# A change to a kernel

A Trainium2 kernel in Tile. Each change is traced through the code before it is run; then its result is given, and at the end why.

## The inputs

From the reference program:

~~~python
kernel_name = 'mk_decoder_postln_d2_seqx_r8_83b1b7'
~~~

The reference program's inputs, by name, type and shape:

~~~text
x: float32 [8, 128, 512]
ctx_4096: float32 [8, 128, 512]
L0_attn_Wq: float32 [512, 512]
L0_attn_bq: float32 [512]
L0_attn_Wk: float32 [512, 512]
L0_attn_bk: float32 [512]
L0_attn_Wv: float32 [512, 512]
L0_attn_bv: float32 [512]
L0_attn_Wo: float32 [512, 512]
L0_attn_bo: float32 [512]
L0_ffn_base_W: float32 [512, 512]
L0_ffn_gate_W: float32 [28, 512]
L0_ffn_lora_A: float32 [28, 8, 512]
L0_ffn_lora_B: float32 [28, 512, 8]
L1_attn_Wqkv: float32 [1536, 512]
L1_attn_q_ln_w: float32 [512]
L1_attn_q_ln_b: float32 [512]
L1_attn_k_ln_w: float32 [512]
L1_attn_k_ln_b: float32 [512]
L1_attn_Wout: float32 [512, 512]
L1_xattn_Wq: float32 [1536, 512]
L1_xattn_Wk: float32 [384, 512]
L1_xattn_Wv: float32 [384, 512]
L1_xattn_Wo: float32 [512, 1536]
L1_ffn_A: float32 [8, 16, 512]
L1_ffn_B: float32 [8, 512, 16]
L1_ffn_Wr: float32 [8, 512]
L1_ffn_br: float32 [8]
~~~

## The kernel

This version passes the check below.

~~~python
import math
from contextlib import ExitStack
import numpy as np
import concourse.bass as bass
import concourse.tile as tile
from concourse import mybir
from concourse.masks import make_identity
from concourse._compat import with_exitstack
F32 = mybir.dt.float32
AF = mybir.ActivationFunctionType
ALU = mybir.AluOpType
AX = mybir.AxisListType
PSUM = bass.MemoryType.PSUM
P = 128
B, S, D = 8, 128, 512
NC = D // P
H, HD = 32, 16
E0, R0 = 28, 8
XH, KV, XD = 16, 4, 96
G = XH // KV
H1, R1 = 8, 16
TOPK = int(2 * math.log(S))
EPS = 1e-5
SCALE = 1.0 / math.sqrt(HD)
BIG = -1e30
C_CAUSAL, C_HEAD = 0, P
N_MASK = P + 2
T_A, T_I, T_W, T_V, T_J = 0, P, 5 * P, 7 * P, 9 * P
N_DFT = 11 * P
def bc(ap, shape):
    return ap.to_broadcast(shape)
@with_exitstack
def decoder(ctx: ExitStack, tc: tile.TileContext, a: dict, out: bass.AP):
    nc = tc.nc
    glob = ctx.enter_context(tc.tile_pool(name="glob", bufs=1))
    xp = ctx.enter_context(tc.tile_pool(name="xp", bufs=10))
    wp = ctx.enter_context(tc.tile_pool(name="wp", bufs=8))
    sm = ctx.enter_context(tc.tile_pool(name="sm", bufs=4))
    ps1 = ctx.enter_context(tc.tile_pool(name="ps1", bufs=4, space=PSUM))
    ps2 = ctx.enter_context(tc.tile_pool(name="ps2", bufs=2, space=PSUM))
    def stage(name, bufs, side=None):
        return tc.tile_pool(name=name, bufs=bufs, side=side, reuse_waits="tile")
    def bank(name):
        return ps1.tile([P, 512], F32, tag="ps1", name=name)
    def banks(name):
        return ps2.tile([P, 2, 512], F32, tag="ps2", name=name)
    def weight(key):
        src = a[key]
        t = wp.tile([P, 2048], F32, tag="w", name=f"w_{key}")
        n = src.shape[1]
        nc.sync.dma_start(t[:, :n], src)
        return t
    def weight4(key):
        return weight(key).rearrange("p (c o) -> p c o", c=NC)
    ident = glob.tile([P, P], F32, tag="ident", name="ident")
    make_identity(nc, ident)
    neghalf = glob.tile([P, 1], F32, tag="neghalf", name="neghalf")
    nc.gpsimd.memset(neghalf, -0.5)
    masks = glob.tile([P, N_MASK], F32, tag="masks", name="masks")
    vecs = glob.tile([P, 2, NC], F32, tag="vecs", name="vecs")
    wf1 = glob.tile([P, NC * (H1 + H1 * R1) + D], F32, tag="wf1", name="wf1")
    one = glob.tile([1, P], F32, tag="one", name="one")
    nc.gpsimd.memset(one, 1.0)
    br = glob.tile([1, H1 + H1 * R1], F32, tag="br", name="br")
    nc.gpsimd.memset(br, 0.0)
    causal = masks[:, C_CAUSAL : C_CAUSAL + P]
    pair = masks[:, C_HEAD : C_HEAD + 2]
    def mm_acc(ps, pairs):
        n = len(pairs)
        for i, (l, r) in enumerate(pairs):
            nc.tensor.matmul(ps, lhsT=l, rhs=r, start=(i == 0), stop=(i == n - 1))
    def normalize(dst, src, name):
        st = sm.tile([P, 6], F32, tag="bnst", name=f"st_{name}")
        nc.vector.bn_stats(st, src)
        mv = sm.tile([P, 2], F32, tag="bnmv", name=f"mv_{name}")
        nc.vector.bn_aggr(mv, st)
        ve = sm.tile([P, 1], F32, tag="ve", name=f"ve_{name}")
        nc.vector.tensor_scalar(ve, mv[:, 1:2], EPS, None, ALU.add)
        rs = sm.tile([P, 1], F32, tag="rs", name=f"rs_{name}")
        nc.gpsimd.tensor_tensor(rs, ve, neghalf, ALU.pow)
        nc.vector.tensor_scalar(dst, src, mv[:, 0:1], rs, ALU.subtract, ALU.mult)
    def add_norm(x_old, ps, name):
        r = xp.tile([P, D], F32, tag="x", name=f"x_{name}")
        nc.vector.tensor_tensor(r, ps, x_old, ALU.add)
        normalize(r, r, name)
        return r
    def transposed(src, n, width, dst, name, engines):
        for i0 in range(0, n, 4):
            k = min(4, n - i0)
            pt = bank(f"pt_{name}_{i0}")
            for i in range(k):
                nc.tensor.transpose(
                    pt[:width, i * P : (i + 1) * P],
                    src[:, (i0 + i) * width : (i0 + i + 1) * width],
                    ident,
                )
            o = dst[:, i0 : i0 + k, :]
            s = pt[:width, : k * P].rearrange("w (k t) -> w k t", k=k)
            if engines[(i0 // 4) % len(engines)] == "v":
                nc.vector.tensor_copy(o, s)
            else:
                nc.scalar.copy(o, s)
    def padded(v):
        return v[:, :, 0:3:2, :]
    class Heads16:
        def __init__(self, pool, units, bias, o_dst, name):
            self.pool, self.units, self.o_dst, self.name = pool, units, o_dst, name
            s = [banks(f"s_{name}_{i}") for i in range(2)]
            for u, (qT, kbd, _) in enumerate(units):
                for r in range(4):
                    rows = slice(32 * r, 32 * r + 32)
                    nc.tensor.matmul(
                        s[r // 2][:, r % 2, u * 256 : (u + 1) * 256],
                        lhsT=qT[rows, :], rhs=kbd[rows], start=True, stop=True,
                    )
            self.e = pool.tile([P, 16, P], F32, tag="e", name=f"e_{name}", bufs=2)
            self.m = sm.tile([P, 16], F32, tag="m", name=f"m_{name}")
            self.su = sm.tile([P, 16], F32, tag="su_a", name=f"su_{name}")
            for i in range(2):
                h = slice(8 * i, 8 * i + 8)
                bias(self.e[:, h, :], s[i], 2 * i)
                nc.vector.tensor_reduce(self.m[:, h], self.e[:, h, :], AX.X, ALU.max, negate=True)
        def exps(self, half):
            for i in range(8 * half, 8 * half + 8):
                nc.scalar.activation(
                    self.e[:, i, :], self.e[:, i, :], AF.Exp,
                    bias=self.m[:, i : i + 1], accum_out=self.su[:, i : i + 1],
                )
            if half:
                rc = sm.tile([P, 16], F32, tag="rc", name=f"rc_{self.name}")
                nc.vector.reciprocal(rc, self.su)
                self.rb = self.pool.tile([P, 2, 8, HD], F32, tag="rb", name=f"rb_{self.name}", bufs=1)
                nc.gpsimd.tensor_copy(
                    self.rb.rearrange("p u (r x) d -> p u r x d", r=4),
                    bc(rc.rearrange("p (r u x) -> p u r x", r=4, u=2).unsqueeze(4), [P, 2, 4, 2, HD]),
                )
        def turn(self):
            self.pT = self.pool.tile([P, 16, P], F32, tag="pT", name=f"pT_{self.name}", bufs=1)
            for i in range(2):
                pt = banks(f"pt_{self.name}_{i}").rearrange("p r (x q) -> p (r x) q", q=P)
                for k in range(8):
                    nc.tensor.transpose(pt[:, k, :], self.e[:, 8 * i + k, :], ident)
                (nc.scalar.copy if i else nc.vector.tensor_copy)(self.pT[:, 8 * i : 8 * i + 8, :], pt)
            pr = bank(f"pr_{self.name}")
            for u in range(2):
                nc.tensor.transpose(pr[:, u * P : (u + 1) * P], self.rb[:, u].rearrange("p h d -> p (h d)"), ident)
            self.rT = self.pool.tile([P, 2, P], F32, tag="rT", name=f"rT_{self.name}", bufs=1)
            nc.scalar.copy(self.rT, pr[:, : 2 * P].rearrange("p (u q) -> p u q", u=2))
        def out(self):
            o = bank(f"o_{self.name}")
            for u, (_, _, v) in enumerate(self.units):
                v = v() if callable(v) else v
                for x in range(2):
                    for r in range(4):
                        nc.tensor.matmul(
                            o[32 * r : 32 * r + 32, u * P : (u + 1) * P],
                            lhsT=v[:, 48 * r + 16 * x : 48 * r + 16 * x + 32],
                            rhs=self.pT[:, 4 * r + 2 * u + x, :], start=(x == 0), stop=(x == 1),
                        )
            nc.vector.tensor_tensor(self.o_dst, o[:, : 2 * P].rearrange("p (u q) -> p u q", u=2), self.rT, ALU.mult)
    xs = [None] * B
    autos = ctx.enter_context(ExitStack())
    cp = autos.enter_context(stage("c0", 1, side="right"))
    attn = ctx.enter_context(ExitStack())
    ap = attn.enter_context(stage("a0", 2))
    bqkv = ap.tile([P, 2, D], F32, tag="bqkv", name="bqkv", bufs=1)
    bq4 = ap.tile([P, NC], F32, tag="bq4", name="bq4", bufs=1)
    dft = cp.tile([P, N_DFT], F32, tag="dft", name="dft")
    cts = [None] * B
    def by_columns(key):
        t = wp.tile([P, NC, NC, P], F32, tag="w", name=f"w_{key}")
        return t, [lambda f=f: nc.sync.dma_start(t[:, f], a[key][:, f]) for f in range(NC)]
    def tokens(p, parts=1):
        t = ap.tile([P, NC, 2 * P], F32, tag="xT", name=f"xT0_{p}")
        for i in range(0, NC, NC // parts):
            nc.sync.dma_start(t[:, i : i + NC // parts], a["xT"][:, p, i : i + NC // parts])
        return t
    def context(p):
        for b in (2 * p, 2 * p + 1):
            cts[b] = cp.tile([P, D], F32, tag="ct", name=f"ct_{b}", bufs=4)
            nc.sync.dma_start(cts[b], a["ctx"][b])
    wq, wq_parts = by_columns("L0_Wq")
    wk, wk_parts = by_columns("L0_Wk")
    wq_parts[0]()
    xts = [tokens(0, 2)]
    nc.sync.dma_start(vecs, a["vecs"])
    wk_parts[0]()
    nc.sync.dma_start(masks, a["masks"])
    wv = weight4("L0_Wv")
    nc.sync.dma_start(bqkv, a["L0_bvo"].partition_broadcast(P))
    for f in range(1, NC):
        wq_parts[f]()
        wk_parts[f]()
    xts.append(tokens(1))
    wo = weight4("L0_Wo")
    for b in range(B):
        xs[b] = xp.tile([P, D], F32, tag="x", name=f"x_in_{b}")
        nc.sync.dma_start(xs[b], a["x"][b])
    nc.sync.dma_start(dft, a["dft"])
    for p in range(2):
        context(p)
    wbase = weight4("F0_base")
    wlora = weight("F0_lora")
    w1q = weight4("L1_Wq")
    w1k = weight4("L1_Wk")
    nc.sync.dma_start(wf1, a["F1"])
    nc.sync.dma_start(br[:, :H1], a["F1_br"].unsqueeze(0))
    vs = {}
    def values(p, j):
        v = ap.tile([P, H // 2, 3, HD], F32, tag="v", name=f"v0_{p}_{j}", bufs=3)
        nc.gpsimd.memset(v[:, :, 1, :], 0.0)
        vs[p, j] = v
        pv = bank(f"pv0_{p}_{j}")
        mm_acc(pv, [(xts[p][:, c, j * P : (j + 1) * P], wv[:, c, :]) for c in range(NC)])
        by_head = lambda t: t.rearrange("p (a x d) -> p a x d", x=2, d=HD)
        nc.vector.tensor_tensor(padded(v), by_head(pv), by_head(bqkv[:, 0, :]), ALU.add)
    def queries_keys(p, f):
        pqk = bank(f"pqk0_{p}_{f}")
        mm_acc(pqk[:, : 2 * P], [(wq[:, f, c, :], xts[p][:, c, :]) for c in range(NC)])
        qT = ap.tile([P, 2 * P], F32, tag="qT", name=f"qT0_{p}_{f}")
        nc.scalar.activation(qT, pqk[:, : 2 * P], AF.Identity, bias=bq4[:, f : f + 1], scale=SCALE)
        mm_acc(pqk[:, 2 * P :], [(wk[:, f, c, :], xts[p][:, c, :]) for c in range(NC)])
        kbd = ap.tile([P, 2, 2 * P], F32, tag="kbd", name=f"kbd0_{p}_{f}")
        nc.vector.scalar_tensor_tensor(
            kbd,
            bc(pqk[:, 2 * P :].unsqueeze(1), [P, 2, 2 * P]),
            vecs[:, 1, f : f + 1],
            bc(pair.unsqueeze(2), [P, 2, 2 * P]),
            ALU.add,
            ALU.mult,
        )
        return qT, kbd
    def causal_bias(e, s, r0):
        nc.vector.tensor_tensor(
            e, s.rearrange("p r (x k) -> p (r x) k", k=P), bc(causal.unsqueeze(1), [P, 8, P]), ALU.add
        )
    def projection(b, oT):
        po = bank(f"po0_{b}")
        mm_acc(po, [(oT[:, b % 2, c, :], wo[:, c, :]) for c in range(NC)])
        nc.gpsimd.tensor_tensor(xs[b], xs[b], bqkv[:, 1, :], ALU.add)
        xs[b] = add_norm(xs[b], po, f"a0_{b}")
    def swapped(t):
        return t[:, 1:3, :]
    class Correlated:
        def __init__(self, p):
            self.p, self.bs, self.ex, self.ri = p, (2 * p, 2 * p + 1), [None] * 2, [None] * 2
        def spectra(self):
            ps = {}
            for n, src in (("a", xs), ("b", cts)):
                ps[n] = banks(f"p{n}_{self.p}")
                for i in range(2):
                    for h, b in enumerate(self.bs):
                        nc.tensor.matmul(
                            ps[n][64 * h : 64 * h + 64, i, :],
                            lhsT=dft[:, T_A + 64 * i : T_A + 64 * i + 64], rhs=src[b], start=True, stop=True,
                        )
                if n == "a":
                    xa = cp.tile([P, 3, D], F32, tag="sp", name=f"xa_{self.p}", bufs=2)
                    nc.scalar.copy(xa[:, 0:2, :], ps[n])
                    nc.scalar.copy(xa[:, 2, :], ps[n][:, 0, :])
            self.pr = [cp.tile([P, 2, D], F32, tag="prod", name=f"pr_{self.p}_{i}", bufs=3) for i in range(2)]
            nc.vector.tensor_tensor(self.pr[0], ps["b"], xa[:, 0:2, :], ALU.mult)
            nc.vector.tensor_tensor(self.pr[1], ps["b"], swapped(xa), ALU.mult)
        def correlate(self):
            pc = banks(f"pc_{self.p}")
            for i in range(NC):
                cols = slice(i * P, (i + 1) * P)
                for n in range(4):
                    for h in range(2):
                        rows = slice(64 * h, 64 * h + 64)
                        nc.tensor.matmul(
                            pc[:, h, cols], lhsT=self.pr[n // 2][rows, n % 2, cols],
                            rhs=dft[rows, T_I + n * P : T_I + (n + 1) * P], start=(n == 0), stop=(n == 3),
                        )
            self.co = cp.tile([P, 2, NC, P], F32, tag="co", name=f"co_{self.p}")
            nc.scalar.copy(self.co.rearrange("p h c t -> p h (c t)"), pc)
        def chosen(self, h):
            b, co = self.bs[h], self.co[:, h]
            top = sm.tile([P, NC, 8], F32, tag="top", name=f"top_{b}")
            nxt = sm.tile([P, NC, 8], F32, tag="nxt", name=f"nxt_{b}")
            wk1 = cp.tile([P, NC, P], F32, tag="wk1", name=f"wk1_{b}")
            wk2 = cp.tile([P, NC, P], F32, tag="wk2", name=f"wk2_{b}")
            for i in range(NC):
                nc.vector.max(top[:, i, :], co[:, i, :])
                nc.vector.match_replace(wk1[:, i, :], top[:, i, :], co[:, i, :], BIG)
                nc.vector.max(nxt[:, i, :], wk1[:, i, :])
            nc.vector.memset(nxt[:, :, TOPK - 8 :], BIG)
            for i in range(NC):
                nc.vector.match_replace(wk2[:, i, :], nxt[:, i, :], wk1[:, i, :], BIG)
            ex = cp.tile([P, NC, P], F32, tag="ex", name=f"ex_{b}", bufs=2)
            nc.gpsimd.tensor_tensor(ex, co, bc(top[:, :, 0:1], [P, NC, P]), ALU.subtract)
            nc.scalar.activation(ex, ex, AF.Exp)
            nc.vector.scalar_tensor_tensor(ex, wk2, BIG, ex, ALU.is_equal, ALU.mult)
            su = sm.tile([P, NC], F32, tag="su", name=f"su_{b}")
            nc.vector.tensor_reduce(su, ex, AX.X, ALU.add)
            rc = sm.tile([P, NC], F32, tag="rcw", name=f"rcw_{b}")
            nc.vector.reciprocal(rc, su)
            nc.gpsimd.tensor_tensor(ex, ex, bc(rc.unsqueeze(2), [P, NC, P]), ALU.mult)
            self.ex[h] = ex
        def shifted(self, h):
            b = self.bs[h]
            wT = cp.tile([P, NC, P], F32, tag="wT", name=f"wT_{b}")
            transposed(self.ex[h].rearrange("p c t -> p (c t)"), NC, P, wT, f"wT_{b}", "a")
            pv = banks(f"pvf_{b}")
            pw = banks(f"pw_{b}")
            for i in range(2):
                nc.tensor.matmul(
                    pv[:, i, :], lhsT=dft[:, T_V + i * P : T_V + (i + 1) * P], rhs=cts[b], start=True, stop=True
                )
            for i in range(2):
                nc.tensor.matmul(
                    pw[:, i, :], lhsT=dft[:, T_W + i * P : T_W + (i + 1) * P],
                    rhs=wT.rearrange("p c t -> p (c t)"), start=True, stop=True,
                )
            wf = cp.tile([P, 3, D], F32, tag="sp", name=f"wf_{b}", bufs=2)
            nc.scalar.copy(wf[:, 0:2, :], pw)
            nc.scalar.copy(wf[:, 2, :], pw[:, 0, :])
            vw = [cp.tile([P, 2, D], F32, tag="prod", name=f"vw_{b}_{i}", bufs=3) for i in range(2)]
            nc.vector.tensor_tensor(vw[0], pv, wf[:, 0:2, :], ALU.mult)
            nc.gpsimd.tensor_tensor(vw[0][:, 0, :], vw[0][:, 0, :], vw[0][:, 1, :], ALU.add)
            nc.vector.tensor_tensor(vw[1], pv, swapped(wf), ALU.mult)
            nc.gpsimd.tensor_tensor(vw[1][:, 0, :], vw[1][:, 1, :], vw[1][:, 0, :], ALU.subtract)
            self.ri[h] = [t[:, 0, :] for t in vw]
        def done(self, h):
            b = self.bs[h]
            po = bank(f"poc_{b}")
            mm_acc(po, [(dft[:, T_J + i * P : T_J + (i + 1) * P], self.ri[h][i]) for i in range(2)])
            xs[b] = add_norm(xs[b], po, f"c0_{b}")
        def pieces(self):
            return [
                self.spectra, None,
                self.correlate, lambda: self.chosen(0),
                lambda: self.shifted(0), lambda: self.chosen(1),
                lambda: self.done(0), lambda: self.shifted(1),
                lambda: self.done(1),
            ]
    nc.vector.tensor_scalar(bq4, vecs[:, 0, :], SCALE, None, ALU.mult)
    NP = B // 2
    steps = [(p, f) for p in range(NP) for f in range(NC)]
    begun = 2 * NC
    autos_of = [Correlated(p) for p in range(NP)]
    beside = {}
    for p in range(2):
        for i, piece in enumerate(autos_of[p].pieces()):
            if piece:
                beside.setdefault((begun + NC * p + i // 2, i % 2), []).append(piece)
    def auto(n, place):
        for piece in beside.pop((n, place), []):
            piece()
    oTs = []
    turned = prev = None
    qk = queries_keys(0, 0)
    for n, (p, f) in enumerate(steps):
        if f == 0:
            oTs.append(ap.tile([P, 2, NC, P], F32, tag="oT", name=f"oT0_{p}"))
        qT, kbd = qk
        units = []
        for j in range(2):
            toks = slice(j * P, (j + 1) * P)
            units.append((qT[:, toks], kbd[:, :, toks], lambda p=p, f=f, j=j: vs[p, j].rearrange("p a x d -> p (a x d)")[:, f * 192 : (f + 1) * 192]))
        now = Heads16(ap, units, causal_bias, oTs[p][:, :, f, :], f"a0_{p}_{f}")
        now.exps(0)
        if turned:
            turned.out()
        if n + 1 < len(steps):
            qk = queries_keys(*steps[n + 1])
        if prev:
            prev.turn()
        auto(n, 0)
        now.exps(1)
        if f < 2:
            values(p, f)
        if p and 0 < f < 3:
            projection(2 * p - 3 + f, oTs[p - 1])
        if f == 1 and p and p + 1 < NP:
            xts.append(tokens(p + 1))
        auto(n, 1)
        if n == begun + NC:
            context(2)
        turned, prev = prev, now
    assert set(beside) <= {(len(steps), 0)}
    turned.out()
    prev.turn()
    autos_of[1].done(1)
    autos_of[2].spectra()
    context(3)
    prev.out()
    autos_of[2].correlate()
    for j in range(2):
        projection(B - 2 + j, oTs[NP - 1])
    attn.close()
    w1v = weight4("L1_Wv")
    w1o = weight4("L1_Wo")
    xw = {k: weight(f"X_{k}") for k in ("k", "v")}
    layer = ctx.enter_context(ExitStack())
    fp = layer.enter_context(stage("f0", 2))
    kp = layer.enter_context(stage("a1k", 1))
    qp = layer.enter_context(stage("a1q", 2))
    NG = E0 + E0 * R0
    HG = E0 * R0 // 2
    wga = wlora[:, : NC * NG].rearrange("p (c o) -> p c o", c=NC)
    wlb = wlora[:HG, NC * NG : NC * NG + 2 * D].rearrange("p (j o) -> p j o", j=2)
    lgs = [fp.tile([P, E0 + 6], F32, tag=f"lg{i}", name=f"lg_{i}", bufs=1) for i in range(3)]
    twos = [fp.tile([P, 8], F32, tag=f"two{i}", name=f"two_{i}", bufs=1) for i in range(3)]
    for i in range(3):
        nc.gpsimd.memset(lgs[i][:, E0:], BIG)
        nc.gpsimd.memset(twos[i][:, 2:8], BIG)
    fp_tokens = {}
    def turned_for_experts(b):
        fp_tokens[b] = fp.tile([P, NC, P], F32, tag="xT", name=f"xTf0_{b}", bufs=3)
        transposed(xs[b], NC, P, fp_tokens[b], f"xTf0_{b}", "a")
    def routed(b):
        xT = fp_tokens.pop(b)
        pg = bank(f"pg_{b}")
        mm_acc(pg[:, :NG], [(xT[:, c, :], wga[:, c, :]) for c in range(NC)])
        lg, two = lgs[b % 3], twos[b % 3]
        nc.scalar.copy(lg[:, :E0], pg[:, :E0])
        top = sm.tile([P, 8], F32, tag="topg", name=f"topg_{b}")
        nc.vector.max(top, lg)
        nc.vector.tensor_copy(two[:, 0:2], top[:, 0:2])
        lr = fp.tile([P, E0 + 6], F32, tag="lr", name=f"lr_{b}")
        nc.vector.match_replace(lr, two, lg, BIG)
        gx = fp.tile([P, E0], F32, tag="gx", name=f"gx_{b}")
        nc.vector.tensor_scalar(gx, lg[:, :E0], top[:, 0:1], None, ALU.subtract)
        nc.scalar.activation(gx, gx, AF.Exp)
        nc.vector.scalar_tensor_tensor(gx, lr[:, :E0], BIG, gx, ALU.is_equal, ALU.mult)
        su = sm.tile([P, 1], F32, tag="sug", name=f"sug_{b}")
        nc.vector.tensor_reduce(su, gx, AX.X, ALU.add)
        rc = sm.tile([P, 1], F32, tag="rcg", name=f"rcg_{b}")
        nc.vector.reciprocal(rc, su)
        nc.vector.tensor_scalar(gx, gx, rc, 16.0 / R0, ALU.mult, ALU.mult)
        hs = fp.tile([P, E0, R0], F32, tag="hs", name=f"hs_{b}")
        nc.vector.tensor_tensor(
            hs, pg[:, E0:NG].rearrange("p (e r) -> p e r", e=E0), bc(gx.unsqueeze(2), [P, E0, R0]), ALU.mult
        )
        return xT, hs
    def expert_sum(b, xT, hs):
        hT = fp.tile([HG, 2, P], F32, tag="hT", name=f"hT_{b}")
        transposed(hs.rearrange("p e r -> p (e r)"), 2, HG, hT, f"hT_{b}", "a")
        po = bank(f"pof0_{b}")
        mm_acc(
            po,
            [(xT[:, c, :], wbase[:, c, :]) for c in range(NC)] + [(hT[:, j, :], wlb[:, j, :]) for j in range(2)],
        )
        xs[b] = add_norm(xs[b], po, f"f0_{b}")
    alibi = kp.tile([P, H, P], F32, tag="alibi", name="alibi")
    nc.sync.dma_start(alibi, a["alibi"])
    lnv = kp.tile([P, 4, D], F32, tag="lnv", name="lnv")
    nc.sync.dma_start(lnv, a["L1_ln"].partition_broadcast(P))
    nc.gpsimd.tensor_scalar(lnv[:, 0:2, :], lnv[:, 0:2, :], SCALE, None, ALU.mult)
    def turned_tokens(b):
        xT = qp.tile([P, NC, P], F32, tag="xT", name=f"xTa1_{b}")
        transposed(xs[b], NC, P, xT, f"xTa1_{b}", "a")
        return xT
    def normed(i, b, xT):
        n, w = (("q", w1q), ("k", w1k))[i]
        pq = bank(f"p{n}1_{b}")
        mm_acc(pq, [(xT[:, c, :], w[:, c, :]) for c in range(NC)])
        q = qp.tile([P, D], F32, tag=n, name=f"{n}1_{b}")
        nc.vector.tensor_scalar(q, pq, 8.0, -8.0, ALU.min, ALU.max)
        normalize(q, q, f"{n}1_{b}")
        nc.gpsimd.tensor_tensor(q, q, lnv[:, 2 * i, :], ALU.mult)
        nc.gpsimd.tensor_tensor(q, q, lnv[:, 2 * i + 1, :], ALU.add)
        return q
    def values(b, xT):
        pv = bank(f"pv1_{b}")
        mm_acc(pv, [(xT[:, c, :], w1v[:, c, :]) for c in range(NC)])
        v = qp.tile([P, H // 2, 3, HD], F32, tag="v", name=f"v1_{b}")
        nc.gpsimd.memset(v[:, :, 1, :], 0.0)
        nc.vector.tensor_scalar(padded(v), pv.rearrange("p (a x d) -> p a x d", x=2, d=HD), 8.0, -8.0, ALU.min, ALU.max)
        return v.rearrange("p a x d -> p (a x d)")
    def turned_both(b, q, k):
        qT = ap.tile([P, NC, P], F32, tag="qT", name=f"qT1_{b}")
        transposed(q, NC, P, qT, f"qT1_{b}", "a")
        pt = bank(f"pTk1_{b}")
        for c in range(NC):
            nc.tensor.transpose(pt[:, c * P : (c + 1) * P], k[:, c * P : (c + 1) * P], ident)
        kbd = ap.tile([P, 2, D], F32, tag="kbd", name=f"kbd1_{b}")
        nc.vector.tensor_tensor(kbd, bc(pt.unsqueeze(1), [P, 2, D]), bc(pair.unsqueeze(2), [P, 2, D]), ALU.mult)
        return qT, kbd
    def projection(b, oT):
        po = bank(f"po1_{b}")
        mm_acc(po, [(oT[:, c, :], w1o[:, c, :]) for c in range(NC)])
        xs[b] = add_norm(xs[b], po, f"a1_{b}")
    def alibi_bias(f):
        def bias(e, s, r0):
            heads = alibi[:, 8 * f : 8 * f + 16, :].rearrange("p (u r x) k -> p r u (x k)", u=2, r=4)
            nc.vector.tensor_tensor(
                e.rearrange("p (r u x) k -> p r u (x k)", r=2, u=2),
                s.rearrange("p r (u y) -> p r u y", u=2),
                heads[:, r0 : r0 + 2],
                ALU.add,
            )
        return bias
    routes = {}
    def route(b):
        routes[b] = routed(b)
    def expert(b):
        expert_sum(b, *routes[b])
    T, R, E = turned_for_experts, route, expert
    third, fourth = autos_of[2:]
    T(0)
    third.chosen(0)
    R(0)
    T(1)
    R(1)
    third.shifted(0)
    third.chosen(1)
    E(0)
    T(2)
    third.done(0)
    R(2)
    third.shifted(1)
    fourth.spectra()
    E(1)
    T(3)
    third.done(1)
    fourth.correlate()
    R(3)
    fourth.chosen(0)
    E(2)
    T(4)
    R(4)
    fourth.shifted(0)
    fourth.chosen(1)
    E(3)
    T(5)
    xT = turned_tokens(0)
    fourth.done(0)
    R(5)
    E(4)
    fourth.shifted(1)
    raw = [normed(i, 0, xT) for i in range(2)]
    E(5)
    T(6)
    R(6)
    fourth.done(1)
    autos.close()
    ap = layer.enter_context(stage("a1", 2))
    v = values(0, xT)
    xT = turned_tokens(1)
    qk = turned_both(0, *raw)
    E(6)
    T(7)
    R(7)
    NS = XD // 32
    NX = G * NS
    last_stage = ctx.enter_context(ExitStack())
    cross = [last_stage.enter_context(stage("x1a", 1, side="right"))]
    wxk = xw["k"][:, : NC * KV * XD].rearrange("p (c o) -> p c o", c=NC)
    wxv = xw["v"][:, : NC * KV * XD].rearrange("p (c o) -> p c o", c=NC)
    wqs = []
    class Front:
        def __init__(self, pr):
            self.pr = pr
            self.cT = cross[0].tile([P, NC, 2 * P], F32, tag="cT", name=f"cT_{pr}", bufs=1)
            nc.sync.dma_start(self.cT, a["ctxT"][:, pr])
            self.xT = cross[0].tile([P, NC, 2 * P], F32, tag="xT", name=f"xTx1_{pr}", bufs=1)
            self.v = cross[pr % 2].tile([P, 2, 2, KV * XD], F32, tag="v", name=f"vx_{pr}", bufs=1)
            self.pieces = [lambda: self.values(0, 0), self.tokens, lambda: self.values(0, 1)]
            self.pieces += [lambda j=j: self.values(1, j) for j in range(2)]
            self.pieces += [lambda n=n: self.keys(n) for n in range(NS)]
            self.pieces += [lambda i=i: self.queries(i) for i in range(0, NX, 2)]
        def tokens(self):
            for j in range(2):
                transposed(xs[2 * self.pr + j], NC, P, self.xT[:, :, j * P : (j + 1) * P], f"xTx1_{self.pr}_{j}", "a")
        def values(self, s, j):
            toks = slice(j * P, (j + 1) * P)
            src = self.xT if s else self.cT
            pv = bank(f"pvx_{self.pr}_{j}_{s}")
            mm_acc(pv[:, : KV * XD], [(src[:, c, toks], wxv[:, c, :]) for c in range(NC)])
            nc.vector.tensor_copy(self.v[:, j, s, :], pv[:, : KV * XD])
        def begin(self):
            self.kT = cross[1].tile([P, NS, 2, 2 * P], F32, tag="kT", name=f"kTx_{self.pr}")
            self.qT = cross[1].tile([P, NX, 2 * P], F32, tag="qT", name=f"qTx_{self.pr}")
        def keys(self, n):
            if n == 0:
                self.begin()
            pk = bank(f"pkx_{self.pr}_{n}")
            for s, src in enumerate((self.cT, self.xT)):
                mm_acc(
                    pk[:, s * 2 * P : (s + 1) * 2 * P],
                    [(wxk[:, c, n * P : (n + 1) * P], src[:, c, :]) for c in range(NC)],
                )
            nc.vector.tensor_copy(self.kT[:, n], pk.rearrange("p (s t) -> p s t", s=2))
        def queries(self, i):
            pq = bank(f"pqx_{self.pr}_{i}")
            for d in range(2):
                w = wqs[(i + d) // 4]
                cols = slice((i + d) % 4 * P, ((i + d) % 4 + 1) * P)
                mm_acc(pq[:, d * 2 * P : (d + 1) * 2 * P], [(w[:, c, cols], self.xT[:, c, :]) for c in range(NC)])
            nc.scalar.copy(self.qT[:, i : i + 2, :], pq.rearrange("p (d t) -> p d t", d=2))
        def go(self, n):
            for _ in range(min(n, len(self.pieces))):
                self.pieces.pop(0)()
    front = Front(0)
    turned = prev = oT_before = None
    for b in range(B):
        qT, kbd = qk
        v_now = v
        oT = ap.tile([P, NC, P], F32, tag="oT", name=f"oT1_{b}")
        for f in (0, 2):
            units = []
            for i in (f, f + 1):
                feats = slice(i * P, (i + 1) * P)
                units.append((qT[:, i, :], kbd[:, :, feats], v_now[:, i * 192 : (i + 1) * 192]))
            now = Heads16(ap, units, alibi_bias(f), oT[:, f : f + 2, :], f"a1_{b}_{f}")
            now.exps(0)
            if turned:
                turned.out()
            if b + 1 < B:
                if f == 0:
                    raw = [normed(0, b + 1, xT)]
                else:
                    qk = turned_both(b + 1, *raw)
            if b == 0:
                E(7) if f == 0 else None
            if b == B - 1:
                front.go(1)
            if prev:
                prev.turn()
            now.exps(1)
            if b + 1 < B:
                if f == 0:
                    raw.append(normed(1, b + 1, xT))
                else:
                    v = values(b + 1, xT)
            if b == B - 1:
                front.go(1)
            if f == 2:
                if b:
                    projection(b - 1, oT_before)
                if b + 2 < B:
                    xT = turned_tokens(b + 2)
            turned, prev = prev, now
        oT_before = oT
    turned.out()
    prev.turn()
    front.go(1)
    prev.out()
    projection(B - 1, oT)
    layer.close()
    for k in ("q0", "q1", "q2"):
        wqs.append(weight4(f"X_{k}"))
    wos = [weight(f"X_o{i}").rearrange("p (c o) -> p c o", c=4) for i in range(3)]
    with stage("x1b", 2, side="right") as ap, stage("f1", 2, side="right") as fp:
        cross.append(ap)
        NL = H1 + H1 * R1
        wra = wf1[:, : NC * NL].rearrange("p (c o) -> p c o", c=NC)
        wb = wf1[:, NC * NL :]
        class Heads8:
            def __init__(self, qT, kT, su, h0, name):
                self.su, self.h0, self.name = su, h0, name
                sc = [banks(f"s_{name}_{i}") for i in range(2)]
                for u in range(2):
                    for n in range(NS):
                        for g in range(KV):
                            rows = slice(32 * g, 32 * g + 32)
                            nc.tensor.matmul(
                                sc[g // 2][:, g % 2, u * 256 : (u + 1) * 256],
                                lhsT=qT[rows, (h0 + u) * NS + n, :], rhs=kT[rows, n], start=(n == 0), stop=(n == NS - 1),
                            )
                self.s = [t.rearrange("p g (u k) -> p (g u) k", u=2) for t in sc]
                self.m = sm.tile([P, 8], F32, tag="mx", name=f"m_{name}")
                for i in range(2):
                    nc.vector.tensor_reduce(self.m[:, 4 * i : 4 * i + 4], self.s[i], AX.X, ALU.max, negate=True)
                nc.vector.tensor_scalar(self.m, self.m, 1.0 / math.sqrt(XD), None, ALU.mult)
                self.e = ap.tile([P, 8, 2 * P], F32, tag="e", name=f"e_{name}")
            def exps(self, half):
                for i in range(4):
                    j = 4 * half + i
                    nc.scalar.activation(
                        self.e[:, j, :], self.s[half][:, i, :], AF.Exp,
                        bias=self.m[:, j : j + 1], scale=1.0 / math.sqrt(XD), accum_out=self.su[:, j : j + 1],
                    )
            def turn(self, pT):
                for g in range(KV):
                    pt = bank(f"pt_{self.name}_{g}")
                    for s in range(2):
                        for u in range(2):
                            i = 2 * s + u
                            nc.tensor.transpose(
                                pt[:, i * P : (i + 1) * P], self.e[:, 2 * g + u, s * P : (s + 1) * P], ident
                            )
                    o = pT[:, :, g, self.h0 : self.h0 + 2, :].rearrange("p s u t -> p s (u t)")
                    i = pt.rearrange("p (s x) -> p s x", s=2)
                    if g % 2 == 0:
                        nc.vector.tensor_copy(o, i)
                    else:
                        nc.scalar.copy(o, i)
        def spread(b, su):
            rc = sm.tile([P, 2, KV, 2], F32, tag="rcx", name=f"rcx_{b}")
            nc.vector.reciprocal(rc.rearrange("p x g u -> p (x g u)"), su.rearrange("p x i -> p (x i)"))
            rb = ap.tile([P, G, KV, 32], F32, tag="rb", name=f"rbx_{b}", bufs=1)
            nc.gpsimd.tensor_copy(
                rb.rearrange("p (x u) g d -> p x u g d", x=2),
                bc(rc.rearrange("p x g u -> p x u g").unsqueeze(4), [P, 2, 2, KV, 32]),
            )
            return rb
        def turned_spread(b, rb):
            pr = bank(f"prx_{b}")
            for h in range(G):
                nc.tensor.transpose(pr[:, h * P : (h + 1) * P], rb[:, h].rearrange("p g d -> p (g d)"), ident)
            rT = ap.tile([P, 512], F32, tag="rT", name=f"rTx_{b}", bufs=1)
            nc.scalar.copy(rT, pr)
            return rT
        def mixed(b, v, pT, rT, oT):
            for n in range(NS):
                po = bank(f"o_x1_{b}_{n}")
                for s in range(2):
                    for g in range(KV):
                        nc.tensor.matmul(
                            po[32 * g : 32 * g + 32, :],
                            lhsT=v[:, s, g * XD + 32 * n : g * XD + 32 * n + 32],
                            rhs=pT[:, s, g].rearrange("p h t -> p (h t)"), start=(s == 0), stop=(s == 1),
                        )
                nc.vector.tensor_tensor(oT[:, n, :], po, rT, ALU.mult)
        def projection(b, oT):
            po = bank(f"pox_{b}")
            mm_acc(
                po,
                [
                    (oT[:, n, h * P : (h + 1) * P], wos[(h * NS + n) // 4][:, (h * NS + n) % 4, :])
                    for n in range(NS)
                    for h in range(G)
                ],
            )
            xs[b] = add_norm(xs[b], po, f"x1_{b}")
        def turned_low(b):
            xT = fp.tile([P, NC, P], F32, tag="xT", name=f"xTf1_{b}")
            transposed(xs[b], NC, P, xT, f"xTf1_{b}", "a")
            return xT
        def scored(b, xT):
            pl = bank(f"pl_{b}")
            mm_acc(pl[:, :NL], [(xT[:, c, :], wra[:, c, :]) for c in range(NC)] + [(one, br)])
            m = sm.tile([P, 1], F32, tag="m1", name=f"m1_{b}")
            nc.vector.tensor_reduce(m, pl[:, :H1], AX.X, ALU.max, negate=True)
            lg = sm.tile([P, H1], F32, tag="lg1", name=f"lg1_{b}")
            su = sm.tile([P, 1], F32, tag="su1", name=f"su1_{b}")
            nc.scalar.activation(lg, pl[:, :H1], AF.Exp, bias=m, accum_out=su)
            rc = sm.tile([P, 1], F32, tag="rc1", name=f"rc1_{b}")
            nc.vector.reciprocal(rc, su)
            ls = fp.tile([P, H1, R1], F32, tag="ls", name=f"ls_{b}")
            nc.vector.scalar_tensor_tensor(
                ls, pl[:, H1:NL].rearrange("p (h r) -> p h r", h=H1), rc, bc(lg.unsqueeze(2), [P, H1, R1]), ALU.mult, ALU.mult
            )
            return ls
        def last(b, ls):
            pt = bank(f"pt_lT_{b}")
            nc.tensor.transpose(pt[:, :P], ls.rearrange("p h r -> p (h r)"), ident)
            lT = fp.tile([P, P], F32, tag="lT", name=f"lT_{b}")
            nc.scalar.mul(lT, pt[:, :P], H1 * 32.0 / R1)
            po = bank(f"pof1_{b}")
            nc.tensor.matmul(po, lhsT=lT, rhs=wb, start=True, stop=True)
            y = add_norm(xs[b], po, f"f1_{b}")
            nc.sync.dma_start(out[b], y)
        front.go(14)
        nxt = prev = None
        done, tokens_low, scores_low = [], [], []
        def low_rank():
            if done and not tokens_low:
                b = done.pop(0)
                tokens_low.append((b, turned_low(b)))
            now = tokens_low.pop(0) if tokens_low else None
            ls = scored(*now) if now else None
            if done:
                b = done.pop(0)
                tokens_low.append((b, turned_low(b)))
            if scores_low:
                last(*scores_low.pop(0))
            if now:
                scores_low.append((now[0], ls))
        mix = None
        for b in range(B):
            pr, j = divmod(b, 2)
            if j == 0 and nxt:
                front = nxt
            toks = slice(j * P, (j + 1) * P)
            su = sm.tile([P, 2, 8], F32, tag="sux", name=f"su_x1_{b}")
            for hh in range(2):
                now = Heads8(front.qT[:, :, toks], front.kT[:, :, :, toks], su[:, hh], 2 * hh, f"x1_{b}_{hh}")
                now.exps(0)
                if b >= B - 2:
                    if hh == 0:
                        low_rank()
                        prev.turn(pT)
                        rT = turned_spread(b - 1, rb)
                        now.exps(1)
                        low_rank()
                    else:
                        mix(rT)
                        pT = ap.tile([P, 2, KV, G, P], F32, tag="pT", name=f"pT_x1_{b}", bufs=1)
                        prev.turn(pT)
                        now.exps(1)
                elif hh == 0:
                    if prev:
                        prev.turn(pT)
                        rT = turned_spread(b - 1, rb)
                    now.exps(1)
                    if mix:
                        mix(rT)
                    if j == 0:
                        nxt = Front(pr + 1)
                    nxt.go(2 + j)
                else:
                    nxt.go(3)
                    pT = ap.tile([P, 2, KV, G, P], F32, tag="pT", name=f"pT_x1_{b}", bufs=1)
                    prev.turn(pT)
                    now.exps(1)
                    nxt.go(2)
                prev = now
            rb = spread(b, su)
            def mix(rT, b=b, v=front.v[:, j], pT=pT):
                oT = ap.tile([P, NS, 512], F32, tag="oT", name=f"oTx_{b}", bufs=1)
                mixed(b, v, pT, rT, oT)
                projection(b, oT)
                done.append(b)
        low_rank()
        low_rank()
        prev.turn(pT)
        rT = turned_spread(B - 1, rb)
        mix(rT)
        while done or tokens_low or scores_low:
            low_rank()
def _mask_table():
    q, k = np.arange(P)[:, None], np.arange(P)[None, :]
    t = np.zeros((P, N_MASK), np.float32)
    t[:, C_CAUSAL : C_CAUSAL + P] = np.where(k <= q, 0.0, BIG)
    t[:, C_HEAD : C_HEAD + 2] = (np.arange(P)[:, None] // HD) % 2 == np.arange(2)
    return t
def _alibi_table():
    q, k = np.arange(P)[:, None], np.arange(P)[None, :]
    slopes = np.float32(1.0) / np.power(np.float32(2.0), (np.arange(H, dtype=np.float32) + 1) * np.float32(8.0 / H))
    rel = np.where(k <= q, k - q, -1e32).astype(np.float32)
    return slopes[None, :, None] * rel[:, None, :]
def _dft_table():
    t = np.zeros((P, N_DFT), np.float64)
    s = np.arange(P)
    def waves(n, rows, freqs):
        w = 2 * np.pi * ((rows[:, None] * freqs) % n) / n
        return np.cos(w), np.sin(w)
    f = np.arange(64)
    last = (-1.0) ** s
    cos, sin = waves(S, s, f)
    sin[:, 0] = last
    t[:, T_A : T_A + 64], t[:, T_A + 64 : T_A + P] = cos, sin
    cos, sin = waves(S, f, s)
    c = np.where(f == 0, 1.0, 2.0)[:, None] / S
    parts = [c * cos, c * cos, c * sin, -c * sin]
    parts[1][0] = last / S
    for n, part in enumerate(parts):
        t[:, T_I + n * P :][:, :P] = np.concatenate([part, part])
    n = 2 * S - 1
    cos, sin = waves(n, np.arange(n), s)
    t[:, T_W : T_W + P], t[:, T_W + P : T_W + 2 * P] = cos[:S], sin[:S]
    for i, whole in enumerate((cos, sin)):
        t[: S - 1, T_V + i * P :][:, :P] = whole[: S - 1]
        t[S - 1, T_V + i * P :][:P] = whole[S - 1 :].sum(0)
    c = np.where(s == 0, 1.0, 2.0)[:, None] / n
    cos, sin = waves(n, s, s)
    t[:, T_J : T_J + P], t[:, T_J + P : T_J + 2 * P] = c * cos, c * sin
    return t.astype(np.float32)
def _rows(w):
    return np.ascontiguousarray(w.T.reshape(-1, P, w.shape[0]).transpose(1, 0, 2)).reshape(P, -1)
def _layouts(i):
    x, c = i["x"], i["ctx_4096"]
    xT = x.reshape(B // 2, 2 * P, NC, P).transpose(3, 0, 2, 1)
    cT = c.reshape(B // 2, 2 * S, NC, P).transpose(3, 0, 2, 1)
    wqkv = i["L1_attn_Wqkv"]
    cols = lambda v: v.reshape(NC, P).T
    HG = E0 * R0 // 2
    lora_b = np.zeros((P, 2 * D), np.float32)
    lora_b[:HG] = i["L0_ffn_lora_B"].transpose(0, 2, 1).reshape(2, HG, D).transpose(1, 0, 2).reshape(HG, 2 * D)
    a = {
        "x": x,
        "xT": xT,
        "ctx": c,
        "ctxT": cT,
        "masks": _mask_table(),
        "dft": _dft_table(),
        "alibi": _alibi_table(),
        "vecs": np.stack(
            [cols(i[k]) for k in ("L0_attn_bq", "L0_attn_bk")], axis=1
        ),
        "L1_ln": np.stack([i[f"L1_attn_{k}"] for k in ("q_ln_w", "q_ln_b", "k_ln_w", "k_ln_b")]),
        "L0_bvo": np.stack([i["L0_attn_bv"], i["L0_attn_bo"]]),
        "F0_base": _rows(i["L0_ffn_base_W"]),
        "F0_lora": np.concatenate(
            [_rows(np.concatenate([i["L0_ffn_gate_W"], i["L0_ffn_lora_A"].reshape(E0 * R0, D)])), lora_b], axis=1
        ),
        "F1": np.concatenate(
            [
                _rows(np.concatenate([i["L1_ffn_Wr"], i["L1_ffn_A"].reshape(H1 * R1, D)])),
                i["L1_ffn_B"].transpose(0, 2, 1).reshape(H1 * R1, D),
            ],
            axis=1,
        ),
        "F1_br": i["L1_ffn_br"],
        "L1_Wo": _rows(i["L1_attn_Wout"]),
        "X_v": _rows(i["L1_xattn_Wv"]),
    }
    for n in "qkvo":
        a[f"L0_W{n}"] = _rows(i[f"L0_attn_W{n}"])
        if n in "qk":
            a[f"L0_W{n}"] = a[f"L0_W{n}"].reshape(P, NC, NC, P).transpose(0, 2, 1, 3)
    for n, j in zip("qkv", range(3)):
        a[f"L1_W{n}"] = _rows(wqkv[j * D : (j + 1) * D])
    NS = XD // 32
    wq = i["L1_xattn_Wq"].reshape(KV, G, NS, 32, D).transpose(1, 2, 0, 3, 4).reshape(3, 512, D)
    wo = i["L1_xattn_Wo"].reshape(D, KV, G, NS, 32).transpose(0, 2, 3, 1, 4).reshape(D, 3, 512)
    for j in range(3):
        a[f"X_q{j}"] = _rows(wq[j])
        a[f"X_o{j}"] = _rows(wo[:, j])
    a["X_k"] = _rows(i["L1_xattn_Wk"].reshape(KV, NS, 32, D).transpose(1, 0, 2, 3).reshape(KV * XD, D))
    return {k: np.ascontiguousarray(v) for k, v in a.items()}
def kernel(**inputs):
    import concourse.bacc as bacc
    from concourse.bass_utils import run_bass_kernel_spmd
    arrays = _layouts({k: np.asarray(v) for k, v in inputs.items()})
    nc = bacc.Bacc("TRN2", target_bir_lowering=False, num_devices=1)
    aps = {
        k: nc.dram_tensor(f"in_{k}", v.shape, mybir.dt.from_np(v.dtype), kind="ExternalInput").ap()
        for k, v in arrays.items()
    }
    out = nc.dram_tensor("out_0", (B, S, D), F32, kind="ExternalOutput").ap()
    with tile.TileContext(nc) as tc:
        decoder(tc, aps, out)
    r = run_bass_kernel_spmd(nc, [{f"in_{k}": v for k, v in arrays.items()}], core_ids=[0])
    return r.results[0]["out_0"]
~~~

## The check

Each version is built for the chip and then run in the instruction-level simulator with its race detector on. The run must end, and the outputs must be finite and agree with the reference within bounds. A version can fail by a data race, a semaphore race, a deadlock, NaN or inf, wrong values, a read of memory that it has not written, or a refusal by the build. The simulator fills memory that was never written with NaN and refuses most reads of bytes that still belong to an earlier tile. Tile gives a tile its slot at its first write; tiles of one tag take their slots in the order in which the code first writes them, while other ready work may be reordered; a deadlock over slots is found when the kernel is built.

## Change 1, to the kernel above

~~~diff
--- before.py
+++ after.py
@@ -556,8 +556,9 @@
             self.cT = cross[0].tile([P, NC, 2 * P], F32, tag="cT", name=f"cT_{pr}", bufs=1)
             nc.sync.dma_start(self.cT, a["ctxT"][:, pr])
             self.xT = cross[0].tile([P, NC, 2 * P], F32, tag="xT", name=f"xTx1_{pr}", bufs=1)
-            self.v = cross[pr % 2].tile([P, 2, 2, KV * XD], F32, tag="v", name=f"vx_{pr}", bufs=1)
-            self.pieces = [lambda: self.values(0, 0), self.tokens, lambda: self.values(0, 1)]
+            self.v = None
+            self.pieces = [lambda j=j: self.values(0, j) for j in range(2)]
+            self.pieces.insert(0 if pr else 1, self.tokens)
             self.pieces += [lambda j=j: self.values(1, j) for j in range(2)]
             self.pieces += [lambda n=n: self.keys(n) for n in range(NS)]
             self.pieces += [lambda i=i: self.queries(i) for i in range(0, NX, 2)]
@@ -565,6 +566,8 @@
             for j in range(2):
                 transposed(xs[2 * self.pr + j], NC, P, self.xT[:, :, j * P : (j + 1) * P], f"xTx1_{self.pr}_{j}", "a")
         def values(self, s, j):
+            if self.v is None:
+                self.v = cross[self.pr % 2].tile([P, 2, 2, KV * XD], F32, tag="v", name=f"vx_{self.pr}", bufs=1)
             toks = slice(j * P, (j + 1) * P)
             src = self.xT if s else self.cT
             pv = bank(f"pvx_{self.pr}_{j}_{s}")
@@ -745,11 +748,13 @@
                 ls, pl[:, H1:NL].rearrange("p (h r) -> p h r", h=H1), rc, bc(lg.unsqueeze(2), [P, H1, R1]), ALU.mult, ALU.mult
             )
             return ls
-        def last(b, ls):
+        def turned_heads(b, ls):
             pt = bank(f"pt_lT_{b}")
             nc.tensor.transpose(pt[:, :P], ls.rearrange("p h r -> p (h r)"), ident)
             lT = fp.tile([P, P], F32, tag="lT", name=f"lT_{b}")
             nc.scalar.mul(lT, pt[:, :P], H1 * 32.0 / R1)
+            return lT
+        def last(b, lT):
             po = bank(f"pof1_{b}")
             nc.tensor.matmul(po, lhsT=lT, rhs=wb, start=True, stop=True)
             y = add_norm(xs[b], po, f"f1_{b}")
@@ -758,6 +763,7 @@
         nxt = prev = None
         done, tokens_low, scores_low = [], [], []
         def low_rank():
+            heads = (scores_low[0][0], turned_heads(*scores_low.pop(0))) if scores_low else None
             if done and not tokens_low:
                 b = done.pop(0)
                 tokens_low.append((b, turned_low(b)))
@@ -766,8 +772,8 @@
             if done:
                 b = done.pop(0)
                 tokens_low.append((b, turned_low(b)))
-            if scores_low:
-                last(*scores_low.pop(0))
+            if heads:
+                last(*heads)
             if now:
                 scores_low.append((now[0], ls))
         mix = None
@@ -797,11 +803,12 @@
                         prev.turn(pT)
                         rT = turned_spread(b - 1, rb)
                     now.exps(1)
+                    if j == 0:
+                        nxt = Front(pr + 1)
+                    nxt.go(1)
                     if mix:
                         mix(rT)
-                    if j == 0:
-                        nxt = Front(pr + 1)
-                    nxt.go(2 + j)
+                    nxt.go(1 + j)
                 else:
                     nxt.go(3)
                     pT = ap.tile([P, 2, KV, G, P], F32, tag="pT", name=f"pT_x1_{b}", bufs=1)
~~~

### Trace

1. The hunks, in order.
   - `Front.__init__`: `self.v` becomes `None`. The piece list is built as `values(0,0)`, `values(0,1)`, with `self.tokens` inserted at index 1 when `pr` is 0 and at index 0 otherwise.
   - `Front.values`: creates the `v` tile (pool `cross[pr % 2]`, tag "v", bufs=1) on its first call.
   - `last` is split: `turned_heads` holds the transpose of `ls` through a `ps1` bank into `lT` (tag "lT"), and `last` keeps the matmul, norm and store.
   - `low_rank`: `turned_heads` runs at the head of the call, `last` at the old place.
   - The `hh == 0` branch for b < 6: `Front(pr + 1)` and one piece come before `mix(rT)`, and `1 + j` pieces after it.

2. Piece order and counts. For `pr` = 0, `insert(1, ...)` into [v00, v01] gives v00, tokens, v01, the old order. For `pr` of 1 to 3, `insert(0, ...)` gives tokens, v00, v01. Two `values(1, j)`, NS = 3 keys and NX = 12, so six queries, follow: 14 pieces. `lambda j=j` binds j at definition, so no late binding arises.

3. Does `Front(0)` still fit around the opening of `x1b`? At b = 7 of the layer-1 loop, `front.go(1)` runs twice in each of the two `f` trips, then once more before `layer.close()`: five pieces, v00, tokens, v01, v10, v11. `values` uses `cross[0]`, which exists. `keys(0)` calls `begin`, which uses `cross[1]`. That is piece six, run by `front.go(14)` after `cross.append(ap)`. `wqs` is filled by then. The order matches the old one for this front.

4. Is every later front finished before use? Run b = 0: `hh == 0` gives go(1) and go(1), so tokens and v00. `hh == 1` gives go(3): v01, v10, v11, then go(2): k0, k1. b = 1: go(1) is k2, then `mix`, then go(2): q0, q2. `hh == 1` has go(3): q4, q6, q8 and go(2): q10. The list is empty at 14 before b = 2 sets `front = nxt`. b = 2, 3 and b = 4, 5 repeat it for fronts 2 and 3. At b = 6 and 7 no front is made.

5. Can `front.v` be `None` where `mix` captures it? `v=front.v[:, j]` is evaluated at the end of trip b, when `front` is `Front(b // 2)` with all pieces run. The first `values` call assigned the tile, so the subscript acts on a tile.

6. The central question: does the next front's `v` take the slot that the delayed `mix` still needs? At b = 2 the pending `mix` is that of b = 1, which reads `v` of front 0 in `cross[0]`. `nxt = Front(2)` has `2 % 2 = 0`, so the same one-slot tag. A write of v before `mix` in the code would wait for readers not yet issued. Now the piece before `mix` is `tokens`, which in SBUF writes only `self.xT`. v00, with both the `tile()` call and the first write, comes with `nxt.go(1 + j)` after `mix(rT)`. The four trips of s and g in `mixed` are thus recorded as readers first, and Tile draws the release wait from them. At b = 4 the pending `mix` is b = 3, front 1, pool `cross[1]`, and `Front(3)` uses `cross[1]`: the same arrangement. At b = 0 `mix` is `None`.

7. The odd trips: at b = 1 the piece before `mix` is `keys(2)`, writing `kT` of front 1 at n = 2. The pending `mix` of b = 0 reads `v` of front 0, `pT`, `rT` and `oT`. No buffer is shared, other than rotating `ps1` banks.

8. `cT` and `xT`, one slot each in `cross[0]`, are now written earlier. At b = 2, `Front(2)` starts its `cT` DMA and tokens writes `xT`. The old readers are front 1's values, keys and queries, all recorded by the end of b = 1 (step 4). `mix` reads neither tile. The tokens input is `xs[4]` and `xs[5]`, the layer-1 results; `projection(b, oT)` in a mix replaces only `xs[1]` there. At b = 4 it reads `xs[6]`, `xs[7]`, and `mix` replaces `xs[3]`.

9. `kT` and `qT` have two slots (pool bufs 2). Front 2's are first written at b = 2, `hh == 1`; the slot belongs to front 0, whose last reader is `Heads8` at b = 1, `hh == 1`. Recorded earlier, so no cycle.

10. PSUM. `tokens` takes two `ps1` banks one after the other, each freed by `nc.scalar.copy` into `xT`, whose slot is free by step 8. `mixed` then takes three and `projection` one, each freed by a vector operation. With four slots, every release depends on earlier code. The two `ps2` tiles of `now` are last read by `exps(0)` and `exps(1)`, which still come before the new front calls. Bank conflicts between engines are a matter of Tile's own dependencies; no two live tiles share a bank.

11. `rT`, `pT`, `oT` with bufs=1: `rT` is written by `turned_spread` before `mix` and next rewritten one trip later; `pT` of trip b is first written in `hh == 1`, after `mix` of b - 1. None of the moved pieces touches them.

12. `low_rank`: does the tuple read the right item? `(scores_low[0][0], turned_heads(*scores_low.pop(0)))` evaluates left to right: the batch number first, then the pop, guarded by `if scores_low`. The old code popped before `scores_low.append`, so the item is identical. `last(*heads)` receives (b, lT).

13. First trips: at b = 6, `done` is [0..4]. Call 1 has no heads; it turns batch 0, scores it, turns batch 1. Call 2 turns heads of 0, scores 1, turns 2, ends with `last(0)`. "xT" in `f1` has two slots: xT of 2 waits for `scored(0)`, already issued. `ls` of 0 is consumed before `ls` of 1, and one `lT` is live at a time out of two. The order of tag "x" tiles is as before: x1 tiles from `mix`, f1 tiles from `last`; live ones are at most eight `xs` plus a result or two, within ten slots. The final `while` loop drains until `scores_low` is empty, so batch 7 gets stored.

14. Operands: the transpose goes PE to PSUM, `nc.scalar.mul` reads PSUM and writes SBUF, and the matmul reads `lT` and `wb` from SBUF. These are the old instructions, displaced. The Trainium skill's PSUM page lets ScalarE read that memory. The `start=True, stop=True` matmul of `last` writes a whole bank of its own and overwrites it, so bits left by others do not matter. No tile was enlarged or added, so space stays put.

15. Weighing. No fault was found. The riskiest new access is the lazily created `v` of fronts 2 and 3 against the pending `mix`; it is closed by `self.pieces.insert(0 if pr else 1, self.tokens)`, which keeps `values` behind `mix(rT)`. The arithmetic is unchanged, only the issue order moves. The forecast is that the version passes.

Verdict before the run: it passes the check (chance of passing: 95 in 100).

### Result

The version passed the check.

## Why change 1 passed

A near version read memory that it had not written, or went out of bounds:

~~~text
RuntimeError: Attempt to read data for sbuf tensor xTx1_0_3119 (id: 510) accessed memory that's potentially conflicting with
  - wk1_7_2781 (line 281, id: 430)
~~~

From that version to this one:

~~~diff
--- before.py
+++ after.py
@@ -558,15 +558,12 @@
             self.xT = cross[0].tile([P, NC, 2 * P], F32, tag="xT", name=f"xTx1_{pr}", bufs=1)
             self.v = None
-            self.pieces = [self.tokens] if pr else []
-            self.pieces += [lambda j=j: self.values(0, j) for j in range(2)]
-            self.pieces += [] if pr else [lambda: self.tokens_of(1)]
+            self.pieces = [lambda j=j: self.values(0, j) for j in range(2)]
+            self.pieces.insert(0 if pr else 1, self.tokens)
             self.pieces += [lambda j=j: self.values(1, j) for j in range(2)]
             self.pieces += [lambda n=n: self.keys(n) for n in range(NS)]
             self.pieces += [lambda i=i: self.queries(i) for i in range(0, NX, 2)]
-        def tokens_of(self, j):
-            transposed(xs[2 * self.pr + j], NC, P, self.xT[:, :, j * P : (j + 1) * P], f"xTx1_{self.pr}_{j}", "a")
         def tokens(self):
             for j in range(2):
-                self.tokens_of(j)
+                transposed(xs[2 * self.pr + j], NC, P, self.xT[:, :, j * P : (j + 1) * P], f"xTx1_{self.pr}_{j}", "a")
         def values(self, s, j):
             if self.v is None:
@@ -643,5 +640,5 @@
     turned.out()
     prev.turn()
-    front.tokens_of(0)
+    front.go(1)
     prev.out()
     projection(B - 1, oT)
~~~

The easiest place to break is the order of front 0's pieces against its `go` calls. At b = 7 of the layer-1 loop, `front.go(1)` runs twice in each of two `f` trips: four pieces. Here these are `values(0, 0)`, `tokens`, `values(0, 1)`, `values(1, 0)`. `values(1, 0)` reads `self.xT[:, c, 0:128]`, and `self.pieces.insert(0 if pr else 1, self.tokens)` puts both halves' writer two pieces earlier. The fifth call, after `prev.turn()`, runs `values(1, 1)`.

The near version listed v00, v01, `tokens_of(1)`, `values(1, 0)` and left half 0 to `front.tokens_of(0)`, which stands after the loop. So the fourth piece read half 0 of `xTx1_0` before any write. Those bytes lie where the closed `c0` pool had held `wk1_7`, and the message names that pair of tensors; the reading instruction is likely the matmul in `values(1, 0)`, which the message does not name.

The deciding rule, every slice of a tile that a matmul reads must be written before it is read in code order, comes from the code and the check. The original kernel had the same v00, tokens, v01 order. The simulator's pass says nothing about a chip.

The trace in hindsight. The forecast was right. Steps 2 and 3 decided it: they listed v00, tokens, v01, v10, v11 and placed the five calls, which puts the writer of `xT` before `values(1, 0)`. They never asked that question, and step 15 quoted the `insert` line for another reason, the `v` slot against `mix`.

False: step 6, "The four trips of s and g in `mixed`": two values of `s` by KV = 4 give eight matmuls per `n`, 24 over NS = 3. Its conclusion stands.

Also false: step 9, "Front 2's are first written at b = 2, `hh == 1`", holds only for `kT`, whose `keys(0)` runs there. By step 4's count `queries(0)`, the first write of `qT`, comes at b = 3, `hh == 0`. The last reader of the old slot is still earlier in the code, so that conclusion stands too.

The pass settles, in the simulator, the order of `v` and the earlier `cT` and `xT`. What a write of `v` before `mix` would do is not run.

To carry over. When pieces of a work list are reordered, count the `go` calls up to each reader and check that every slice it reads was written by an earlier piece, not by a call placed after the loop.
